# A change to a kernel

A Trainium2 kernel in raw Bass. Each change is traced through the code before it is run; then its result is given, and at the end why.

## The inputs

From the reference program:

~~~python
kernel_name = 'mk_conv_attn_hybrid_d2_conv_nchw96_f8f633'
~~~

The reference program's inputs, by name, type and shape:

~~~text
x: float32 [8, 96, 64, 64]
L0_conv_ln1_g: float32 [96]
L0_conv_ln1_b: float32 [96]
L0_conv_skip_scale: float32 [96]
L0_conv_ln2_g: float32 [96]
L0_conv_ln2_b: float32 [96]
L0_conv_skip_scale2: float32 [96]
L0_conv_in_proj_w: float32 [384, 96]
L0_conv_conv2d_w: float32 [192, 1, 3, 3]
L0_conv_conv2d_b: float32 [192]
L0_conv_x_proj_w: float32 [4, 38, 192]
L0_conv_dt_projs_w: float32 [4, 192, 6]
L0_conv_dt_projs_b: float32 [4, 192]
L0_conv_A_logs: float32 [768, 16]
L0_conv_Ds: float32 [768]
L0_conv_out_norm_g: float32 [192]
L0_conv_out_norm_b: float32 [192]
L0_conv_out_proj_w: float32 [96, 192]
L0_conv_cab_w1: float32 [32, 96, 3, 3]
L0_conv_cab_b1: float32 [32]
L0_conv_cab_w2: float32 [96, 32, 3, 3]
L0_conv_cab_b2: float32 [96]
L0_conv_ca_w1: float32 [3, 96, 1, 1]
L0_conv_ca_b1: float32 [3]
L0_conv_ca_w2: float32 [96, 3, 1, 1]
L0_conv_ca_b2: float32 [96]
L1_attn_Wqkv: float32 [96, 288]
L1_attn_bqkv: float32 [288]
L1_attn_Wff: float32 [96, 96]
L1_attn_bff: float32 [96]
L1_ffn_W1: float32 [384, 96]
L1_ffn_b1: float32 [384]
L1_ffn_W2: float32 [96, 384]
L1_ffn_b2: float32 [96]
~~~

## The kernel

This version passes the check below. Parts that the changes do not touch are left out, as marked.

~~~python
import concourse.bass as bass
import numpy as np
from concourse import mybir
from contextlib import ExitStack
F32 = mybir.dt.float32
BF16 = mybir.dt.bfloat16
F16 = mybir.dt.float16
F8 = mybir.dt.float8e5
ALU = mybir.AluOpType
ACT = mybir.ActivationFunctionType
AX_X = mybir.AxisListType.X
NB, C, H, W = 8, 96, 64, 64
L = H * W
DI = 2 * C
DA = 128
DR = DI - DA
# ... lines 17 to 26 left out
HID = 4 * C
MT = HID // 128
SQ3 = 3
EPS = 1e-5
CH = 512
NCH = L // CH
RPC = CH // W
SC = 1024
NSC = L // SC
PAD = W + 2
PE_TAPS = 5
HH = H // 2
POOL_ROWS = HH // 4
OWN_ROWS = HH // 4
SLOTS = 2
CREDIT = 4
RING = 7
CRING = 4
BRING = 2
SUMS_AT = ((11,), (12,), (13,), (14,), (15,), (), (0,), (1,), (2,), (3,), (4,), (5,), (6, 7), (8,), (9,), (10,))
OWN_FROM = 6
B_AHEAD = 4
# ... lines 49 to 62 stand in the diff
        ("conv_b", (2,)), ("conv_wr", (9,)), ("dt_b", (6,)), ("ln1", (2,)), ("on", (2, 2)),
        ("w_out", (2, C)), ("skip", (1,)), ("ln2", (2,)), ("cab1_b", (1,)), ("cab2_b", (1,)), ("skip2", (1,)), ("ca1", (SQ3,)), ("ca1_b", (1,)),
        ("ca2", (C,)), ("ca2_b", (1,)), ("wq_t", (C + 1,)), ("w_kv", (2 * C,)), ("w_ff", (C,)),
        ("bff_row", (C,)), ("b1", (MT,)), ("b2", (1,)),
        ("ident", (128,)), ("ones_c", (C,)), ("ones_di", (128,)), ("block3", (C,)), ("groups", (GROUPS,)),
        ("minus_ab", (2,)), ("heads", (C,)), ("shifts", (C,)), ("eps", (1,)), ("one", (1,)),
    ):
        cols[name] = (at, shape)
        at += int(np.prod(shape))
    return cols, at
def phase_columns():
    at, cols = 0, {}
    for name, shape in (("w_in", (512,)), ("w_x3", (NDIR, 3, XR3)), ("cab1", (3, C)), ("cab2", (3, C))):
        cols[name] = (at, shape)
        at += int(np.prod(shape))
    return cols, at
def setup_columns():
    at, cols = 0, {}
    for name, shape in (("conv_w", (9,)), ("a_log", (6, NS)), ("ds", (2, NDIR)), ("dt_w", (8, 128)), ("sel", (2, NS)), ("w1_t", (HID,)), ("w2_t", (MT, C))):
        cols[name] = (at, shape)
        at += int(np.prod(shape))
    return cols, at
def build(nc, x, weights, phase_weights, setup_weights, out, gate_dram, gn_dram):
# ... lines 86 to 123 left out
    def col(name, p=128, i=None):
        first, shape = cols[name]
        ap = wt[0:p, first:first + int(np.prod(shape))]
        if len(shape) == 2:
            ap = ap.rearrange("p (a b) -> p a b", a=shape[0])
        if len(shape) == 3:
            ap = ap.rearrange("p (a b c) -> p a b c", a=shape[0], b=shape[1])
        return ap if i is None else ap[:, i:i + 1]
# ... lines 132 to 154 left out
    gate_r = at("gate_r", [128, L // 2], F32, 4 * KB16)
    gn_work = at("gn_work", [C, 352], F32, C0 + 512 + 23552)
    conv_diag = at("conv_diag", [128, PE_TAPS, 128], F32, C0 + 512 + 20480)
    rest = at("rest", [PIECE, SLOTS, CH], F32, C0 + 512)
    ua = big("ua", 0)
    ur = big("ur", KB16)
    parts = at("parts", [XR3, NDIR, L], BF16, 2 * KB16)
    HALF = KB16 // 2
    conv_acc = at("conv_acc", [128, SC], F32, 5 * KB16)
    conv_tap = at("conv_tap", [128, 2, CH], F32, 5 * KB16 + SC * 4)
    ur_rows = at("ur_rows", [128, L // 2], F32, 2 * KB16 + HALF)
    ur_cols = at("ur_cols", [DR, W, HH], F32, 3 * KB16 + HALF)
    xf_nat = big("xf_nat", B0, XROWS)
    xf_col = [at(f"xf_col{i}", [XROWS, L // 2], F32, o) for i, o in enumerate((C0 + 512 + 12288, 5 * KB16 + HALF))]
    hi, mid, low = ([at(f"{n}{i}", [PIECE, L], BF16, o) for i, o in enumerate(where)]
                    for n, where in (("hi", (B1, 4 * KB16)), ("mid", (B1 + HALF, 4 * KB16 + HALF)),
                                     ("low", (C0 + 512 + 4096, 5 * KB16))))
    ya = big("ya", 4 * KB16)
    yr = big("yr", 5 * KB16)
    y5 = big("y5", 0)
    KB4 = SC * 4
    scan_place = iter(range(B0, B0 + 64 * KB4, KB4))
# ... lines 177 to 183 stand in the diff
    sqa = big("sqa", KB16)
    sqr = big("sqr", 2 * KB16, DR)
    rs = big("rs", 3 * KB16)
    gate_a2 = big("gate_a2", B0)
    gate_r2 = big("gate_r2", B1, DR)
    gn_2 = big("gn_2", B2, C)
    x1 = big("x1", KB16, C)
    cen2 = big("cen2", 2 * KB16, C)
    sq2 = big("sq2", 3 * KB16, C)
    rs2 = big("rs2", 0, C)
    cpad = at("cpad", [C, H + 2, W], F32, B0)
    hs = at("hs", [C, H + 2, W], F32, B1)
    cb = big("cb", 2 * KB16, C)
    side = big("side", B2, C)
    x_nat2 = big("x_nat2", C0 + 512 + 4096, C)
    small = at("small", [128, 128], F32, C0)
    post_w = at("post_w", [128, n_pcols - post_col], F32, C0 + 512 + 20480)
    x2 = x1
    cen3 = big("cen3", 3 * KB16, C)
    sq3 = big("sq3", 0, C)
    rs3 = big("rs3", 5 * KB16, C)
    tn = big("tn", 4 * KB16, C + 1)
    kv = at("kv", [128, GROUPS, 2 * C], F32, B0)
    kv_m = at("kv_m", [C, C], F32, B2)
    m_sb = at("m_sb", [C, C], F32, B2 + 512)
    f_sb = at("f_sb", [C + 1, C], F32, B2 + 1024)
    x3 = big("x3", 2 * KB16, C)
    KB1 = CH * 2
    h16 = at("h16", [128, 2, MT, CH], F16, B0)
    h16b = at("h16b", [128, 2, MT, CH], F16, B0 + 6 * KB1)
    h8 = at("h8", [128, 2, MT, CH], F8, B0 + 12 * KB1)
    y16 = at("y16", [C, 2, CH], F16, B0 + 15 * KB1)
    y16b = at("y16b", [C, 2, CH], F16, B0 + 17 * KB1)
    q1 = at("q1", [C, 2, CH], F8, B0 + 19 * KB1)
    setup = at("setup", [128, n_scols], F32, 0)
    dt_r = at("dt_r", [XR3, 8, 128], F32, KB16)
    w_x3_sb = at("w_x3_sb", [128, post_col - x3_col], F32, 2 * KB16)
    w_x3_up = at("w_x3_up", [128, post_col - x3_col], F32, 3 * KB16)
    with ExitStack() as ctx:
        ps2 = [ctx.enter_context(nc.psum_tensor(f"ps{i}", [128, SC], F32)) for i in range(4)]
        ps = [[t[:, s * CH:(s + 1) * CH] for s in range(SLOTS)] for t in ps2]
        setup_names = """w_loaded setup_act setup_dve setup_pool""".split()
# ... lines 226 to 233 stand in the diff
        yr_copied on_mean_mm on_centered on_squared on_var_mm on_log on_rsqrt on_unit sq_added gated
        out_mm x1_ready ln2_mean_mm ln2_centered ln2_squared ln2_var_mm ln2_log ln2_rsqrt ln2_unit
        cpad_zero ln2_ready hs_zero cab1_mm sides_out side_mm gelu_out cab2_mm cb_out pooled
        pool_mm pool_mean ca1_mm ca1_out ca2_mm ca_ready x_back x1_skipped x2_ready t1_mean_mm t1_centered t1_squared
        t1_var_mm t1_log t1_rsqrt tn_ready tn_one kv_mm kv_copied kvt_mm kvt_out m_mm m_out f_mm f_out
        attn_mm x3_ready t2_mean_mm t2_centered t2_squared t2_var_mm t2_log t2_rsqrt q1_ready h_mm
        h_half h_biased h_quant y_mm y_half y_biased y_ready stored last_stored""".split()
        names = setup_names + prep_names + post_names
        S = {n: ctx.enter_context(nc.semaphore(n)) for n in names}
        xv = x.rearrange("b c h w -> b c (h w)")
        xt = x.rearrange("b c h w -> b (c h w)").rearrange("b (g p c) -> (b g) p c", p=128, c=C)
        ov = out.rearrange("b c h w -> b c (h w)")
        def load_nat(sp, b, nat_in):
            sp.dma_start(x_nat[:, :], xv[b]).then_inc(nat_in, 16)
# ... lines 248 to 256 stand in the diff
                group_part(dve, j)
            group_moments(dve)
        def group_part(dve, j):
            dve.bn_stats(gn_work[:, 8 * j:8 * j + 6], x_nat[:, j * CH:(j + 1) * CH]).then_inc(S["gn_stats"], 1)
        def group_moments(dve):
            dve.wait_ge(S["gn_stats"], NCH)
            stats = gn_work[:, 0:64].rearrange("p (j s) -> p j s", s=8)[:, :, 0:6]
            dve.bn_aggr(gn_work[:, 64:66], stats).then_inc(S["gn_dve"], 1)
        def group_mean(pe):
            pe.wait_ge(S["gn_dve"], 1)
            pe.matmul(gn_bank[0:C, 0:1], col("block3", C), gn_work[:, 64:65], start=True, stop=True)\
              .then_inc(S["mean_mm"], 1)
        def group_second(dve):
            dve.wait_ge(S["mean_mm"], 1)
            dve.tensor_tensor(gn_work[:, 66:67], gn_work[:, 64:65], gn_bank[0:C, 0:1], ALU.subtract)\
               .then_inc(S["gn_dve"], 1)
            dve.wait_ge(S["gn_dve"], 2)
            dve.scalar_tensor_tensor(gn_work[:, 67:68], gn_work[:, 66:67], gn_work[:, 66:67], gn_work[:, 65:66],
                                     ALU.mult, ALU.add).then_inc(S["gn_dve"], 1)
            dve.wait_ge(S["gn_dve"], 3)
            dve.tensor_copy(gn_work[:, 128:224], gn_work[:, 64:65].broadcast_to([C, C])).then_inc(S["gn_dve"], 1)
            dve.tensor_copy(gn_work[:, 256:352], gn_work[:, 67:68].broadcast_to([C, C])).then_inc(S["gn_dve"], 1)
# ... lines 279 to 283 left out
        def group_root(act):
            act.wait_ge(S["gn_mm"], 1)
            act.activation(gn_scale[:, :], gn_bank[0:C, 64:96], ACT.Ln, bias=col("eps", C)).then_inc(S["gn_act"], 1)
            act.wait_ge(S["gn_act"], 1)
            act.activation(gn_scale[:, :], gn_scale[:, :], ACT.Exp, scale=-0.5).then_inc(S["gn_act"], 1)
# ... lines 289 to 292 left out
        with nc.Block() as block:
# ... lines 294 to 303 left out
            def _(act):
                act.wait_ge(S["w_loaded"], 80 + 16 * GROUPS)
                ln_exp_tables(act)
                group_root(act)
                nc.scalar.activation(a_neg[:, :, :], scol(setup, "a_log"), ACT.Exp).then_inc(S["setup_act"], 1)
            @block.vector
            def _(dve):
# ... lines 311 to 315 left out
                low, up = col("ident")[:, 0:DR], col("ident")[:, DR:128]
                nc.vector.tensor_tensor(fold_w[:, 0:DR], low, up, ALU.add)
                nc.vector.tensor_tensor(fold_w[:, DR:128], low, up, ALU.add)
                for half in range(2):
                    nc.vector.tensor_copy(sel[:, :, half * 128:half * 128 + 128],
                                          scol(setup, "sel", XR3)[:, half, :].unsqueeze(2).broadcast_to([XR3, NS, 128]))
# ... lines 322 to 331 left out
                for i in range(2):
                    nc.vector.tensor_scalar(d_diag[:, i, :], col("ident"), d_sum[:, i:i + 1], None, ALU.mult)
# ... lines 334 to 368 left out
        def sl(j):
            return slice(j * CH, (j + 1) * CH)
        def rows(j, by=0):
            return slice(j * RPC + by, j * RPC + by + RPC)
# ... lines 373 to 392 left out
        def ln_root(act, j, bank, var_mm, root, logged, done, p=C):
            act.wait_ge(var_mm, j + 1)
            act.activation(root[:, sl(j)], bank[0:p, :], ACT.Ln, bias=col("eps", p)).then_inc(logged, 1)
            act.wait_ge(logged, j + 1)
            act.activation(root[:, sl(j)], root[:, sl(j)], ACT.Exp, scale=-0.5).then_inc(done, 1)
# ... lines 398 to 400 left out
        def prep_a(img):
            bank = dict(zip(("turn0", "turn1", "mean", "za", "var", "halo", "xi", "mix"), sum(ps, [])))
            with nc.Block() as block:
# ... lines 404 to 412 left out
                def _(pool):
                    pool.memset(pad_a[:, :, :], 0.0).then_inc(S["pads_zero"], 1)
                    pool.memset(pad_r[:, :, :], 0.0).then_inc(S["pads_zero"], 1)
                    for t in range(PE_TAPS):
                        pool.tensor_tensor(conv_diag[:, t, :], col("ident"), conv_w[:, t:t + 1].broadcast_to([128, 128]),
                                           ALU.mult)
                @block.scalar
                def _(act):
                    ln_exp_tables(act)
                    def affine(j):
                        act.wait_ge(S["ln1_unit"], j + 1)
                        act.activation(cen1[:, sl(j)], cen1[:, sl(j)], ACT.Identity, bias=col("ln1", C, 1),
                                       scale=col("ln1", C, 0)).then_inc(S["ln1_ready"], 1)
                    def z_out(j):
                        act.wait_ge(S["za_mm"], j + 1)
                        act.copy(gate_a[:, sl(j)], bank["za"]).then_inc(S["za_out"], 1)
                        act.wait_ge(S["mix_mm"], j + 1)
                        p = slice(DR, 128) if j < NCH // 2 else slice(0, DR)
                        act.copy(gate_r[p, sl(j % (NCH // 2))], bank["mix"][p, :]).then_inc(S["zr_out"], 1)
# ... lines 432 to 436 left out
                def _(dve):
                    def normalise(j):
                        four = lambda ap: ap.rearrange("p (g t) -> p g t", g=4)
                        scale = gn_scale[:, 4 * j:4 * j + 4].unsqueeze(2).broadcast_to([C, 4, 128])
# ... lines 441 to 446 left out
                        dve.tensor_tensor(four(gn_t[:, sl(j)]), four(bank[f"turn{j % 2}"][0:C, :]), scale, ALU.mult)\
# ... lines 448 to 451 left out
                    def x_out(j):
# ... lines 453 to 457 left out
                        p = slice(0, DR) if j < NCH // 2 else slice(DR, 128)
# ... lines 459 to 470 left out
                def _(pe):
                    w_in = w_in_sb[0:C, :]
                    def turn(j):
                        wait_free(pe, S["gn_scaled"], j, 2)
                        for q in range(4):
                            mm = pe.transpose(bank[f"turn{j % 2}"][0:C, q * 128:(q + 1) * 128], x_tok[:, 4 * j + q, :],
                                              col("ident"))
                        mm.then_inc(S["x_turned"], 1)
                    def in_proj(j):
# ... lines 480 to 490 left out
                        if j == NCH // 2:
                            pe.matmul(bank["halo"][:, 0:W], up, cen1[:, j * CH - W:j * CH], start=True, stop=True)
                            pe.matmul(bank["halo"][:, W:2 * W], low, cen1[:, j * CH:j * CH + W], start=True, stop=True)\
# ... lines 494 to 515 left out
        def prep_b():
# ... lines 517 to 520 left out
            with nc.Block() as block:
                @block.sync
                def _(sp):
# ... lines 524 to 531 left out
                    sp.dma_start(half_of[:, :, 0:HH], ur_cols[:, :, :]).then_inc(S["ur_in"], 16)
                    sp.dma_start(ur[0:DR, 0:L // 2], ur_rows[0:DR, :]).then_inc(S["ur_in"], 16)
                    sp.dma_start(ur[0:DR, L // 2:L], ur_rows[DR:128, :]).then_inc(S["ur_in"], 16)
                    sp.wait_ge(S["xp_hi"], NCH)
                    for g in range(2):
                        to_parts(sp, 0, 0, g, hi).then_inc(S["parts_in"], 16)
                        to_parts_dt(sp, 0, 0, g, hi).then_inc(S["parts_in"], 16)
                    sp.wait_ge(S["xp_out"], NCH)
                    for g in range(2):
                        for kind in range(2):
                            to_rows(sp, 0, 0, g, kind).then_inc(S["bc_stored"], 16)
                    sp.wait_ge(S["xp_mid"], NCH)
                    for g in range(2):
                        to_parts(sp, 0, 1, g, mid).then_inc(S["parts_in"], 16)
                        to_parts_dt(sp, 0, 1, g, mid).then_inc(S["parts_in"], 16)
                    sp.wait_ge(S["xp_low"], NCH)
                    for g in range(2):
                        to_parts(sp, 0, 2, g, low).then_inc(S["parts_in"], 16)
                        to_parts_dt(sp, 0, 2, g, low).then_inc(S["parts_in"], 16)
                    sp.wait_ge(S["xp_out"], NCH + NCH // 2)
                    for g in range(2):
                        for kind in range(2):
                            to_rows(sp, 1, 0, g, kind).then_inc(S["bc_stored"], 16)
                    sp.wait_ge(S["gates_stored"], 48)
                    sp.wait_ge(S["bc_stored"], 8 * 16)
                    sp.wait_ge(S["parts_in"], 12 * 16)
                @block.gpsimd
                def _(pool):
                    def tap_times(t):
                        tap = pad_r[:, t // 3:t // 3 + POOL_ROWS, t % 3:t % 3 + W]
                        pool.tensor_scalar(rc(conv_tap[:, t % 2, :] if t else conv_acc[:, 0:CH]), tap,
# ... lines 563 to 565 left out
                    for t in range(1, 9):
# ... lines 567 to 571 left out
                        pool.tensor_tensor(conv_acc[:, 0:CH], conv_acc[:, 0:CH], conv_tap[:, t % 2, :], ALU.add)\
                            .then_inc(S["conv_sum"], 1)
                    pool.wait_ge(S["ur_in"], 48)
                    pool.wait_ge(S["xp_mm"], NCH)
                    for k in (1, 3):
                        pool.memset(parts[0:6 * NS, k, :], 0.0).then_inc(S["parts_zero"], 1)
                @block.tensor
                def _(pe):
                    for i in range(NCH // SLOTS):
                        wait_free(pe, S["u_ready"], i, len(conv_ring))
                        for s in range(SLOTS):
                            j = i * SLOTS + s
                            for t in range(PE_TAPS):
                                mm = pe.matmul(conv_bank(i)[:, s * CH:(s + 1) * CH], conv_diag[:, t, :],
                                               pad_a[:, rows(j, t // 3), t % 3:t % 3 + W],
                                               start=(t == 0), stop=(t == PE_TAPS - 1))
                        mm.then_inc(S["conv_mm"], 1)
                    def project_a(i):
                        o, j = divmod(i, NCH)
                        if i >= 2 * SLOTS:
                            pe.wait_ge(S["xp_rest"], i - 2 * SLOTS + 1)
                            pe.wait_ge(S["xp_out"], i - 2 * SLOTS + 1)
# ... lines 594 to 600 left out
                    def project_r(i):
                        o, j = divmod(i, NCH)
                        if i == NCH:
                            pe.wait_ge(S["ur_in"], 48)
# ... lines 605 to 608 left out
                        pe.matmul(xp_bank[i % (2 * SLOTS)], weight, src, start=False, stop=True)\
                          .then_inc(S["xp_mm"], 1)
# ... lines 611 to 620 left out
                def _(act):
                    def u_out(i):
                        act.wait_ge(S["conv_taps"], (9 - PE_TAPS) * (i + 1))
                        act.activation(ua[:, i * SC:(i + 1) * SC], conv_bank(i)[:, :], ACT.Silu,
                                       bias=col("conv_b", 128, 0)).then_inc(S["u_ready"], 1)
# ... lines 626 to 630 left out
                    def ur_out(src, first, count):
                        bias = col("conv_b", 128, 1)
                        act.activation(ur_rows[:, first * W:(first + count) * W], src, ACT.Silu, bias=bias)
                        turned = ur_cols[:, :, :].rearrange("p w h -> p h w")[:, first:first + count, :]
                        act.activation(turned, rc(src[0:DR, :]), ACT.Silu, bias=bias[0:DR, :])
                        here = ur[DR:128, :].rearrange("p (w h) -> p h w", h=H)[:, HH + first:HH + first + count, :]
                        return act.activation(here, rc(src[DR:128, :]), ACT.Silu, bias=bias[DR:128, :])
# ... lines 638 to 652 left out
                    def take(i):
# ... lines 654 to 656 left out
                        act.wait_ge(S["xp_mm"], i + 1)
                        act.copy(hi[o][:, sl(j)], xp_bank[i % (2 * SLOTS)][0:PIECE, :]).then_inc(S["xp_hi"], 1)
                        xf = xf_nat[:, sl(j)] if o == 0 else xf_col[j // 4][:, sl(j % 4)]
                        act.copy(xf, xp_bank[i % (2 * SLOTS)][0:XROWS, :]).then_inc(S["xp_out"], 1)
                    def middle(i):
                        o, j = divmod(i, NCH)
                        act.wait_ge(S["xp_rest"], i + 1)
                        act.copy(mid[o][:, sl(j)], rest[:, i % SLOTS, :]).then_inc(S["xp_mid"], 1)
# ... lines 665 to 670 left out
                def _(dve):
                    def r_tap(t, before=0):
                        if before:
                            acc, first, last = rc(conv_acc[:, CH:SC]), POOL_ROWS, POOL_ROWS + OWN_ROWS
# ... lines 675 to 705 left out
                    def remainder(i):
                        o, j = divmod(i, NCH)
                        dve.wait_ge(S["xp_hi"], i + 1)
                        dve.wait_ge(S["xp_out"], i + 1)
                        if i >= SLOTS:
                            dve.wait_ge(S["xp_low"], i - SLOTS + 1)
                        dve.tensor_tensor(rest[:, i % SLOTS, :], xp_bank[i % (2 * SLOTS)][0:PIECE, :],
                                          hi[o][:, sl(j)], ALU.subtract).then_inc(S["xp_rest"], 1)
                    def lowest(i):
                        o, j = divmod(i, NCH)
                        dve.wait_ge(S["xp_mid"], i + 1)
                        dve.tensor_tensor(low[o][:, sl(j)], rest[:, i % SLOTS, :], mid[o][:, sl(j)], ALU.subtract)\
                           .then_inc(S["xp_low"], 1)
# ... lines 719 to 723 left out
        def scan():
            pb, pc, py = ps2[0:2], ps2[2], ps2[3]
            def chunk_at(T, c):
                return c if T < 3 else NSC - 1 - c
            def span(first, n):
                return slice(first, first + n)
# ... lines 730 to 735 left out
            def part_cols(at, k, q, own=slice(0, XR3)):
                return parts[own, k, span(at * SC + q * CH, CH)]
# ... lines 738 to 749 left out
            with nc.Block() as block:
                @block.sync
                def _(sp):
# ... lines 753 to 761 left out
                    def steps(T, c, previous, following):
                        g = c + T * NSC
                        at = chunk_at(T, c)
                        if T == 0 and following[0] == 1:
                            sp.wait_ge(S["bc_stored"], 12 * 16)
                        for n in range(NS):
# ... lines 768 to 774 left out
                            if n + B_AHEAD - NS in POOLED and following:
                                spread_b(following[0], chunk_at(*following), g + 1,
                                         POOLED.index(n + B_AHEAD - NS))
                    def late(i):
                        if i < 4:
                            to_rows(sp, 1, 1, i // 2, i % 2).then_inc(S["bc_stored"], 16)
                        else:
                            p = (i - 4) // 4
                            which = to_parts if i % 2 == 0 else to_parts_dt
                            which(sp, 1, p, i // 2 % 2, (hi, mid, low)[p]).then_inc(S["parts_in"], 16)
                    def spread_b(T, at, g, i):
                        sp.wait_ge(S["dbu_pooled"], g * NP + i - BRING + 1 + CREDIT)
                        spread_row(T, at, 0, POOLED[i], b_sb[:, i % BRING, :], f"b_in_{i % BRING}")
                    for i in range(sum(m < B_AHEAD for m in POOLED)):
                        spread_b(0, 0, 0, i)
                    each_chunk(steps)
                @block.tensor
                def _(pe):
                    pe.sem_inc(S["summed"], CREDIT)
                    def spread(T, at, bank, n):
                        first = (0, 128, 64)[T % 3]
                        own = slice(0, 3 * NS) if T == 0 else slice(0, XR3)
                        for q in range(2):
                            mm = pe.matmul(bank[:, q * CH:(q + 1) * CH], sel[own, n, first:first + 128],
                                           part_cols(at, 2 * (T // 3), q, own), start=True, stop=True)
                        return mm
                    def pre_dt(T, at):
                        ways = [(2 * (T // 3) + T % 3,) * 2] if T % 3 < 2 else \
                            [(2 * (T // 3) + h, 4 + 2 * (T // 3) + h) for h in range(2)]
                        own = slice(6 * NS, XR3) if T == 0 else slice(0, XR3)
                        for q in range(2):
                            for i, (k, w) in enumerate(ways):
                                for p in range(3):
                                    mm = pe.matmul(pc[:, q * CH:(q + 1) * CH], dt_w[own, p, w, :],
# ... lines 809 to 833 stand in the diff
                        pe.wait_ge(S["weighted"], g * NS + n + 1 + CREDIT)
                        for q in range(2):
                            mm = pe.matmul(py[:, q * CH:(q + 1) * CH], col("ident"),
                                           state[:, slot(g, n), q * CH:(q + 1) * CH],
                                           start=(n == 0), stop=False)
                        mm.then_inc(S["summed"], 1)
                        if n == NS - 1:
                            add_y(g // NSC, chunk_at(g // NSC, g % NSC)).then_inc(S["y_summed"], 1)
                    def add_y(T, at):
                        old = (ua, None, ur, ya, None, yr)[T]
                        for q in range(2):
                            o = py[:, q * CH:(q + 1) * CH]
                            if T % 3 == 1:
                                by_col = ya[:, :].rearrange("p (h w) -> p w h", w=W)[:, rows(2 * at + q), :]
                                mm = pe.matmul(rc(o), col("ident"), by_col, start=False, stop=True)
                            else:
                                mm = pe.matmul(o, d_diag[:, T // 2, :] if T in (0, 2) else col("ident"),
                                               old[:, sl(2 * at + q)], start=False, stop=True)
                        return mm
                    def steps(T, c, previous, following):
                        g = c + T * NSC
                        at = chunk_at(T, c)
                        for n in range(NS):
                            if n not in POOLED:
                                pe.wait_ge(S["scanned"], g * NS + n - 1 + CREDIT)
                                spread(T, at, pb[n % 2], n).then_inc(S["b_mm"], 1)
                            for m in SUMS_AT[n]:
                                if n >= OWN_FROM:
                                    add_up(g, m)
                                elif previous:
                                    add_up(g - 1, m)
                            if n == PRE_AT and following:
                                next_at = chunk_at(*following)
                                pe.wait_ge(S["delta_ready"], g + 1)
                                pe.wait_ge(S["du_ready"], g + 1)
# ... lines 869 to 891 stand in the diff
                        if g == 0:
                            act.wait_ge(S["parts_in"], 24 * 16)
                            act.wait_ge(S["bc_stored"], 12 * 16)
                        act.wait_ge(S["y_summed"], g + 1)
                        if T == 5:
                            act.copy(y5[0:DR, span(at * SC, SC)], py[0:DR, :])
                            by_row = y5[DR:128, :].rearrange("p (h w) -> p h w", w=W)
                            last = act.copy(by_row[:, :, span(at * (SC // H), SC // H)],
                                            py[DR:128, :].rearrange("p (w h) -> p h w", h=H))
                        else:
                            last = act.copy(chunk(yr if T == 2 else ya, T, at), like(py[:, :], T))
                        last.then_inc(S["y_taken"], 1)
                    def carry_on(T, g, n):
# ... lines 905 to 929 stand in the diff
                        act.copy(delta[:, :], pc[:, :]).then_inc(S["delta_ready"], 1)
                    def steps(T, c, previous, following):
                        g = c + T * NSC
                        for n in range(NS):
                            if n == 0:
                                act.wait_ge(S["delta_ready"], g + 1)
                            act.wait_ge(S["scanned"], g * NS + n - 1 + CREDIT)
                            act.activation(pb[n % 2][:, :] if n in POOLED else decay[:, n % 2, :], delta[:, :], ACT.Exp,
                                           scale=a_neg[:, T, n:n + 1]).then_inc(S["decayed"], 1)
                            if n > 0:
                                carry_on(T, g, n - 1)
                            elif previous:
                                carry_on(previous[0], g - 1, NS - 1)
                            if n == Y_AT and previous:
# ... lines 944 to 969 stand in the diff
                @block.vector
                def _(dve):
                    dve.sem_inc(S["scanned"], CREDIT)
# ... lines 973 to 979 stand in the diff
                    def steps(T, c, previous, following):
                        g = c + T * NSC
                        after = (following[0], chunk_at(*following)) if following else None
                        way = slice(None, None, 1 if T < 3 else -1)
                        fresh = c == 0
                        for n in range(NS):
                            if n in POOLED:
                                dve.wait_ge(S["dbu_pooled"], g * NP + POOLED.index(n) + 1 + CREDIT)
                                rate, what = pb[n % 2][:, way], dbu[:, POOLED.index(n) % BRING, way]
                            else:
                                dve.wait_ge(S["b_mm"], g * (NS - NP) + sum(m not in POOLED for m in range(n + 1)))
                                if n == 0:
                                    dve.wait_ge(S["du_ready"], g + 1)
                                dve.tensor_tensor(pb[n % 2][:, :], pb[n % 2][:, :], du[:, :], ALU.mult)\
                                   .then_inc(S["dbu_ready"], 1)
                                dve.wait_ge(S["dbu_ready"], g * (NS - NP) + sum(m not in POOLED for m in range(n + 1)))
                                rate, what = decay[:, n % 2, way], pb[n % 2][:, way]
                            if n == NS - 1 and after:
                                next_du(*after, g + 1)
                            dve.wait_ge(S["decayed"], g * NS + n + 1)
                            if g * NS + n >= RING:
                                dve.wait_ge(S["summed"], g * NS + n - RING + 1 + CREDIT)
                            if not fresh:
                                dve.wait_ge(S["carried"], (g - 1) * NS + n + 1 + CREDIT)
# ... lines 1004 to 1010 stand in the diff
                def _(pool):
                    pool.sem_inc(S["weighted"], CREDIT)
                    pool.sem_inc(S["dbu_pooled"], CREDIT)
                    def times_b(T, c, i):
                        g = c + T * NSC
                        pool.wait_ge(S["du_ready"], g + 1)
                        pool.wait_ge(S[f"b_in_{i % BRING}"], b_landed(T, c, i))
                        last = POOLED[i - BRING] if i >= BRING else POOLED[i - BRING] - NS
                        pool.wait_ge(S["scanned"], g * NS + last + 1 + CREDIT)
                        pool.tensor_tensor(dbu[:, i % BRING, :], b_sb[:, i % BRING, :], du[:, :], ALU.mult)\
                            .then_inc(S["dbu_pooled"], 1)
                    def steps(T, c, previous, following):
                        g = c + T * NSC
                        for n in range(NS):
                            if n + 2 in POOLED:
                                times_b(T, c, POOLED.index(n + 2))
                            pool.wait_ge(S["carried"], g * NS + n + 1 + CREDIT)
                            pool.wait_ge(S[f"c_in_{n % CRING}"], c_landed(T, c, n))
                            pool.tensor_tensor(state[:, slot(g, n), :], state[:, slot(g, n), :], c_sb[:, n % CRING, :],
                                               ALU.mult).then_inc(S["weighted"], 1)
                    each_chunk(steps)
        def post(img, b):
# ... lines 1033 to 1038 left out
            with nc.Block() as block:
                @block.sync
                def _(sp):
                    for part, here in ((slice(0, FIRST * CH), "back_first"), (slice(FIRST * CH, L), "back_in")):
# ... lines 1043 to 1049 left out
                    following = (b + 1) % NB
                    sp.wait_ge(S["x1_skipped"], NCH)
                    load_nat(sp, following, S["x_nat_in"])
                    sp.wait_ge(S["side_mm"], NCH)
                    load_tok(sp, following, S["x_tok_in"])
                    for i in range(STORES):
                        sp.wait_ge(S["y_ready"], NCH // STORES * (i + 1))
                        part = slice(i * L // STORES, (i + 1) * L // STORES)
# ... lines 1058 to 1062 left out
                def _(pe):
# ... lines 1064 to 1084 left out
                    def cab1(j):
# ... lines 1086 to 1091 left out
                        for t in range(3):
                            mm = pe.matmul(bank[f"cab1_{j % 2}"][0:C, :], phase_col(post_w, "cab1", C)[:, t, :],
                                           cpad[:, rows(j, t), :], start=(t == 0), stop=(t == 2))
                        mm.then_inc(S["cab1_mm"], 1)
# ... lines 1096 to 1102 left out
                    def cab2(j):
# ... lines 1104 to 1108 left out
                        for t in range(3):
                            mm = pe.matmul(bank[f"cab2_{j % 2}"][0:C, :], phase_col(post_w, "cab2", C)[:, t, :],
                                           hs[:, rows(j, t), :], start=(t == 0), stop=(t == 2))
                        mm.then_inc(S["cab2_mm"], 1)
# ... lines 1113 to 1120 left out
                    def pooled_mean():
                        pe.wait_ge(S["pooled"], NCH + 5)
                        pe.wait_ge(S["ln2_log"], NCH)
                        for t, sums in enumerate((17, 16, 18)):
                            mm = pe.matmul(bank["ca1"][0:C, 0:1], phase_col(post_w, "cab2", C)[:, t, :],
                                           small[0:C, sums:sums + 1], start=(t == 0), stop=(t == 2))
                        mm.then_inc(S["pool_mm"], 1)
                    def kv_proj(j):
# ... lines 1129 to 1132 left out
                        for i in (2 * j, 2 * j + 1):
                            wait_free(pe, S["kv_copied"], i, 2)
                            for q in range(2):
                                t = 2 * i + q
                                mm = pe.matmul(bank[f"kv{i % 2}"][:, q * 2 * C:(q + 1) * 2 * C],
                                               tn[:, t * 128:(t + 1) * 128], col("w_kv", C + 1),
                                               start=True, stop=True)
                            mm.then_inc(S["kv_mm"], 1)
                    def kv_sum(j):
                        pe.wait_ge(S["kv_copied"], 2 * j + 2)
                        for t in range(4 * j, 4 * j + 4):
                            mm = pe.matmul(bank["kvt"][0:C, 0:C], kv[:, t, C:2 * C], kv[:, t, 0:C],
                                           start=(t == 0), stop=(t == GROUPS - 1))
                        if j == NCH - 1:
                            mm.then_inc(S["kvt_mm"], 1)
# ... lines 1148 to 1180 left out
                    def back(j):
                        pe.wait_ge(S["h_quant"], j + 1)
                        wait_free(pe, S["y_half"], j)
                        for m in range(MT):
                            mm = pe.matmul(bank["y"][0:C, :], w2_q[:, m, :], h8[:, j % 2, m, :],
                                           start=(m == 0), stop=(m == MT - 1))
                        mm.then_inc(S["y_mm"], 1)
# ... lines 1188 to 1194 left out
                def _(act):
                    ln_exp_tables(act)
                    def yr_copy(j):
                        act.wait_ge(S["yr_mm"], j + 1)
                        act.copy(yrc[:, sl(j)], bank[f"yr{j % 2}"][0:DR, :]).then_inc(S["yr_copied"], 1)
# ... lines 1200 to 1203 left out
                    def ln2_affine(j):
                        act.wait_ge(S["ln2_unit"], j + 1)
                        act.activation(cpad[:, rows(j, 1), :], rc(cen2[:, sl(j)]), ACT.Identity,
                                       bias=col("ln2", C, 1), scale=col("ln2", C, 0)).then_inc(S["ln2_ready"], 1)
                    def gelu(j):
# ... lines 1209 to 1211 left out
                        for i in range(3):
                            dst, src = (slice(1, W), slice(0, W - 1)) if i == 0 else \
                                (slice(0, W), slice(0, W)) if i == 1 else (slice(0, W - 1), slice(1, W))
                            last = act.activation(hs[32 * i:32 * i + 32, rows(j, 1), dst],
                                                  rc(bank[f"sum{j % 2}"][32 * i:32 * i + 32, :])[:, :, src],
                                                  ACT.Gelu, bias=col("cab1_b")[32 * i:32 * i + 32, :])
                        last.then_inc(S["gelu_out"], 1)
                    def cab2_out(j):
                        act.wait_ge(S["cab2_mm"], j + 1)
                        act.activation(cb[:, sl(j)], bank[f"cab2_{j % 2}"][0:C, :], ACT.Identity,
                                       bias=col("cab2_b", C)).then_inc(S["cb_out"], 1)
                    def mean_out():
                        act.wait_ge(S["pool_mm"], 1)
                        act.activation(small[0:C, 19:20], bank["ca1"][0:C, 0:1], ACT.Identity,
                                       bias=col("cab2_b", C), scale=1.0 / L).then_inc(S["pool_mean"], 1)
                    def squeezed():
                        act.wait_ge(S["ca1_mm"], 1)
                        act.activation(small[0:SQ3, 30:31], bank["ca1"][0:SQ3, 8:9], ACT.Relu,
                                       bias=col("ca1_b", SQ3)).then_inc(S["ca1_out"], 1)
                    def excited():
                        act.wait_ge(S["ca2_mm"], 1)
                        act.activation(small[0:C, 31:32], bank["ca2"][0:C, 0:1], ACT.Sigmoid,
                                       bias=col("ca2_b", C)).then_inc(S["ca_ready"], 1)
                        ln_exp_tables(act)
                    def kv_copy(j):
                        for i in (2 * j, 2 * j + 1):
                            act.wait_ge(S["kv_mm"], i + 1)
                            act.copy(kv[:, 2 * i:2 * i + 2, :],
# ... lines 1240 to 1256 left out
                    act.copy(m_sb[:, :], bank["m"][0:C, 0:C]).then_inc(S["m_out"], 1)
                    def half(j):
                        if j >= 2:
                            act.wait_ge(S["h_biased"], j - 1)
                        for m in range(MT):
                            act.wait_ge(S["h_mm"], j * MT + m + 1)
                            act.copy(h16[:, j % 2, m, :], bank[f"h{m}"]).then_inc(S["h_half"], 1)
                    def y_half(j):
# ... lines 1265 to 1267 left out
                        act.copy(y16[:, j % 2, :], bank["y"][0:C, :]).then_inc(S["y_half"], 1)
                    staggered((2, lambda j: ln_square(act, j, cen3, S["t2_centered"], sq3, S["t2_squared"])),
                              (3, lambda j: ln_root(act, j, bank["t2_var"], S["t2_var_mm"], rs3, S["t2_log"],
                                                    S["t2_rsqrt"])),
                              (5, half), (7, y_half))
# ... lines 1273 to 1292 left out
                def _(dve):
# ... lines 1294 to 1325 left out
                    def sides(j):
# ... lines 1327 to 1330 left out
                        for i in range(3):
                            dst, src = (slice(1, W), slice(0, W - 1)) if i == 0 else \
                                (slice(0, W), slice(0, W)) if i == 1 else (slice(0, W - 1), slice(1, W))
# ... lines 1334 to 1422 left out
def pack(inputs):
# ... lines 1424 to 1452 left out
    for k in range(NDIR):
        half = slice(DR * (k % 2), DR * (k % 2) + DR)
        T, TR = 3 * (k // 2) + k % 2, 3 * (k // 2) + 2
        for p in range(3):
            dt0 = 6 * NS + p * RANK
            to_rows = [(k - k % 2 + i, (k % 2) * 3 * NS + p * NS, RANK + i * NS, NS) for i in range(2)]
            for st, row0, from0, count in to_rows + [(k, dt0, 0, RANK)]:
                wk = g["x_proj_w"][k, from0:from0 + count]
                wx[:, st, k % 2, row0:row0 + count] = wk[:, :DA].T
                wx[half, st, 2, row0:row0 + count] = wk[:, DA:].T
            dtw[dt0:dt0 + RANK, k, :] = g["dt_projs_w"][k, :DA].T
            dtw[dt0:dt0 + RANK, 4 + k, half] = g["dt_projs_w"][k, DA:].T
        a6[:, T], a6[half, TR] = al[k, :DA], al[k, DA:]
        b6[:, T], b6[half, TR] = db[k, :DA], db[k, DA:]
        d2[:, 0, k], d2[half, 1, k // 2] = ds[k, :DA], ds[k, DA:]
    put("w_x3", wx)
    put("a_log", a6)
    put("dt_b", b6)
# ... lines 1471 to 1501 left out
    put("ident", eye)
# ... lines 1503 to 1513 left out
    put("one", _np.full((128, 1), 1.0))
# ... lines 1515 to 1533 left out
~~~

## The check

Each version is built for the chip and then run in the instruction-level simulator with its race detector on. The run must end, and the outputs must be finite and agree with the reference within bounds. A version can fail by a data race, a semaphore race, a deadlock, NaN or inf, wrong values, a read of memory that it has not written, or a refusal by the build. The simulator fills memory that was never written with NaN and refuses most reads of bytes that still belong to an earlier tile.

## Change 1, to the kernel above

~~~diff
--- before.py
+++ after.py
@@ -49,14 +49,12 @@
 POOLED = (2, 5, 7, 10, 13, 15)
 NP = len(POOLED)
 PRE_AT = 2
-TERMS_AT = (5, 10, 13)
 Y_AT = 5
-LN_AT = 7
 CAB1_AT, SUM_AT, CAB2_AT, CA_AT, X2_AT = 8, 12, 18, 22, 25
 GN_AT = 17
 FIRST = 2
 STORES = 4
-LN_EXP_SET = 6
+LN_EXP_SET, SOFTPLUS_SET = 6, 24
 def column_map():
     at, cols = 0, {}
     for name, shape in (
@@ -177,7 +175,7 @@
     def scan_buf(name, ring=None):
         first = [next(scan_place) for _ in range(ring or 1)][0]
         return at(name, [128, SC] if ring is None else [128, ring, SC], F32, first)
-    delta, du, relu_v, zexp = map(scan_buf, ("delta", "du", "relu_v", "zexp"))
+    delta, du = map(scan_buf, ("delta", "du"))
     decay, state, c_sb, b_sb, dbu = (scan_buf(n, r) for n, r in (("decay", 2), ("state", RING), ("c_sb", CRING),
                                                                  ("b_sb", BRING), ("dbu", BRING)))
     yrc = big("yrc", 5 * KB16, DR)
@@ -226,8 +224,7 @@
         prep_names = """w_in_loaded x_turned gn_scaled gn_ready ln1_mean_mm ln1_centered ln1_squared ln1_var_mm ln1_log
         ln1_rsqrt ln1_unit ln1_ready pads_zero xi_mm xi_out mix_mm xr_out za_mm za_out zr_out halo_mm
         gn_stored gates_ready gates_stored conv_mm conv_taps u_ready conv_r conv_p conv_sum ur_ready
-        ur_in xp_mm xp_hi xp_out xp_rest xp_mid xp_low parts_zero bc_stored parts_in pre_mm dt_abs
-        dt_relu dt_exp dt_first dt_ln dt_one dt_rest delta_sum delta_ready du_ready b_mm decayed dbu_ready
+        ur_in xp_mm xp_hi xp_out xp_rest xp_mid xp_low parts_zero bc_stored parts_in pre_mm delta_made delta_ready du_ready b_mm decayed dbu_ready
         dbu_pooled scanned carried weighted summed y_summed y_taken c_in_0 c_in_1 c_in_2 c_in_3 b_in_0
         b_in_1""".split()
         post_names = """x_nat_in x_tok_in gn_stats gn_dve mean_mm gn_mm gn_act scales_ready back_first back_in yr_mm
@@ -248,9 +245,11 @@
         def load_tok(sp, b, tok_in):
             for g in range(GROUPS):
                 sp.dma_start(x_tok[:, g, :], xt[b * GROUPS + g]).then_inc(tok_in, 16)
+        def tables(act, which):
+            act.add_instruction(mybir.InstLoadActFuncSet(name=nc.get_next_instruction_name(),
+                                                         act_func_set_id=which, ins=[], outs=[]))
         def ln_exp_tables(act):
-            act.add_instruction(mybir.InstLoadActFuncSet(name=nc.get_next_instruction_name(),
-                                                         act_func_set_id=LN_EXP_SET, ins=[], outs=[]))
+            tables(act, LN_EXP_SET)
         gn_bank = ps[3][1]
         def group_stats(dve):
             for j in range(NCH):
@@ -809,25 +808,6 @@
                                                    part_cols(at, k, q, own), start=(i == 0 and p == 0),
                                                    stop=(i == len(ways) - 1 and p == 2))
                         mm.then_inc(S["pre_mm"], 1)
-                    def sum_exp(g):
-                        pe.wait_ge(S["dt_relu"], g + 1)
-                        pe.wait_ge(S["dt_exp"], g + 1)
-                        for q in range(2):
-                            half = slice(q * CH, (q + 1) * CH)
-                            pe.matmul(pc[:, half], col("ident"), zexp[:, half], start=True, stop=False)
-                            mm = pe.matmul(pc[:, half], col("ident"), relu_v[:, half], start=False, stop=False)
-                        mm.then_inc(S["dt_first"], 1)
-                    def sum_ln(g):
-                        pe.wait_ge(S["dt_ln"], g + 1)
-                        for q in range(2):
-                            half = slice(q * CH, (q + 1) * CH)
-                            pe.matmul(pc[:, half], col("ident"), relu_v[:, half], start=False, stop=False)
-                    def sum_rest(g):
-                        pe.wait_ge(S["dt_rest"], g + 1)
-                        for q in range(2):
-                            half = slice(q * CH, (q + 1) * CH)
-                            mm = pe.matmul(pc[:, half], col("ident"), zexp[:, half], start=False, stop=True)
-                        mm.then_inc(S["delta_sum"], 1)
                     def add_up(g, n):
                         if n == 0:
                             pe.wait_ge(S["y_taken"], g + CREDIT)
@@ -869,23 +849,12 @@
                                 if g == NSC - 1:
                                     pe.wait_ge(S["parts_in"], 24 * 16)
                                 pre_dt(following[0], next_at)
-                            if following:
-                                if n == TERMS_AT[0]:
-                                    sum_exp(g + 1)
-                                if n == TERMS_AT[1]:
-                                    sum_ln(g + 1)
-                                if n == TERMS_AT[2]:
-                                    sum_rest(g + 1)
                     pre_dt(0, 0)
-                    sum_exp(0)
-                    sum_ln(0)
-                    sum_rest(0)
                     each_chunk(steps)
                     for n in range(SUMS_AT[0][0], NS):
                         add_up(6 * NSC - 1, n)
                 @block.scalar
                 def _(act):
-                    ln_exp_tables(act)
                     for q in ("carried", "y_taken"):
                         act.sem_inc(S[q], CREDIT)
                     def take_y(T, at, g):
@@ -905,25 +874,12 @@
                         last = SC - 1 if T < 3 else 0
                         act.wait_ge(S["scanned"], g * NS + n + 1 + CREDIT)
                         act.copy(carry[:, n:n + 1], state[:, slot(g, n), last:last + 1]).then_inc(S["carried"], 1)
-                    def softplus_abs(T, g):
-                        bias = col("dt_b", 128, T)
+                    def softplus(T, g):
+                        tables(act, SOFTPLUS_SET)
                         act.wait_ge(S["pre_mm"], g + 1)
-                        act.activation(zexp[:, :], pc[:, :], ACT.Abs, bias=bias).then_inc(S["dt_abs"], 1)
-                    def softplus_relu(T, g):
-                        act.activation(relu_v[:, :], pc[:, :], ACT.Relu, bias=col("dt_b", 128, T))\
-                           .then_inc(S["dt_relu"], 1)
-                    def softplus_exp(g):
-                        act.wait_ge(S["dt_abs"], g + 1)
-                        act.activation(zexp[:, :], zexp[:, :], ACT.Exp, scale=-1.0).then_inc(S["dt_exp"], 1)
-                    def softplus_ln(g):
-                        act.wait_ge(S["dt_first"], g + 1)
-                        act.activation(relu_v[:, :], zexp[:, :], ACT.Ln, bias=col("one")).then_inc(S["dt_ln"], 1)
-                    def softplus_one(g):
-                        act.activation(zexp[:, :], zexp[:, :], ACT.Identity, bias=col("one")).then_inc(S["dt_one"], 1)
-                    def softplus_rest(g):
-                        act.wait_ge(S["dt_one"], g + 1)
-                        act.activation(zexp[:, :], zexp[:, :], ACT.Identity, bias=col("one"), scale=-1.0)\
-                           .then_inc(S["dt_rest"], 1)
+                        act.activation(pc[:, :], pc[:, :], ACT.Softplus, bias=col("dt_b", 128, T))\
+                           .then_inc(S["delta_made"], 1)
+                        ln_exp_tables(act)
                     def delta_out(g):
                         act.wait_ge(S["du_ready"], g + 1)
                         act.wait_ge(S["decayed"], g * NS)
@@ -944,26 +900,11 @@
                                 take_y(previous[0], chunk_at(*previous), g - 1)
                             if following:
                                 if n == PRE_AT + 1:
-                                    softplus_abs(following[0], g + 1)
-                                if n == PRE_AT + 2:
-                                    softplus_relu(following[0], g + 1)
-                                    softplus_exp(g + 1)
-                                if n == LN_AT:
-                                    softplus_ln(g + 1)
-                                if n == LN_AT + 1:
-                                    softplus_one(g + 1)
-                                if n == LN_AT + 2:
-                                    softplus_rest(g + 1)
+                                    softplus(following[0], g + 1)
                                 if n == NS - 1:
                                     delta_out(g + 1)
-                    softplus_abs(0, 0)
-                    softplus_relu(0, 0)
-                    softplus_exp(0)
-                    softplus_ln(0)
-                    softplus_one(0)
-                    softplus_rest(0)
-                    act.wait_ge(S["du_ready"], 1)
-                    act.copy(delta[:, :], pc[:, :]).then_inc(S["delta_ready"], 1)
+                    softplus(0, 0)
+                    delta_out(0)
                     each_chunk(steps)
                     carry_on(5, 6 * NSC - 1, NS - 1)
                     take_y(5, 0, 6 * NSC - 1)
@@ -973,7 +914,7 @@
                     def u_of(T, at):
                         return chunk(ur if T % 3 == 2 else ua, T, at)
                     def next_du(T, at, g):
-                        dve.wait_ge(S["delta_sum"], g + 1)
+                        dve.wait_ge(S["delta_made"], g + 1)
                         dve.wait_ge(S["dbu_pooled"], g * NP + CREDIT)
                         dve.tensor_tensor(like(du[:, :], T), like(pc[:, :], T), u_of(T, at), ALU.mult)\
                            .then_inc(S["du_ready"], 1)
@@ -1004,7 +945,7 @@
                             dve.tensor_tensor_scan(state[:, slot(g, n), way], rate, what,
                                                    0.0 if fresh else carry[:, n:n + 1], ALU.mult, ALU.add)\
                                .then_inc(S["scanned"], 1)
-                    dve.wait_ge(S["delta_sum"], 1)
+                    dve.wait_ge(S["delta_made"], 1)
                     dve.tensor_tensor(du[:, :], pc[:, :], u_of(0, 0), ALU.mult).then_inc(S["du_ready"], 1)
                     each_chunk(steps)
                 @block.gpsimd
~~~

### Trace

1. The diff, hunk by hunk.
 a. Constants: TERMS_AT and LN_AT go; SOFTPLUS_SET = 24 arrives; LN_EXP_SET stays 6.
 b. `scan_buf`: relu_v and zexp go, so every scan buffer after `du` moves down by 2 × 4 KiB.
 c. Semaphore names: dt_abs, dt_relu, dt_exp, dt_first, dt_ln, dt_one, dt_rest and delta_sum go; delta_made is new.
 d. `tables(act, which)` is new and `ln_exp_tables` calls it.
 e. PE: sum_exp, sum_ln and sum_rest go with their three call places and the three start calls.
 f. ACT: the load at the start of scan goes. Six softplus functions become one, in place on `pc` (ps2[2], two banks).
 g. ACT steps: one `softplus` at n == 3; the start becomes `softplus(0, 0)` and `delta_out(0)`.
 h. DVE: both waits on delta_sum become waits on delta_made.

2. Names. Do removed names still have users? Every printed use of relu_v, zexp, the dt_* semaphores, TERMS_AT and LN_AT stands on a minus line. `S["delta_made"]` is created from prep_names, as delta_sum was. `col("dt_b", 128, T)` is an existing column. The count of semaphores falls by seven.

3. Buffer shift. Old offsets from B0 in KiB: delta 0, du 4, relu_v 8, zexp 12, decay 16–24, state 24–52, c_sb 52–68, b_sb 68–76, dbu 76–84. New: delta 0, du 4, decay 8–16, state 16–44, c_sb 44–60, b_sb 60–68, dbu 68–76. The new range lies inside the old one. Could a transfer that is open in scan read a place that is now written sooner? The `late` transfers read hi[1], mid[1] and low[1], placed at 4·KB16, 4·KB16+HALF and 5·KB16, and `to_rows(sp, 1, 1, ...)` belongs to the column half, whose buffer is at 5·KB16+HALF; none is based on B0. The sources of order 0, in B1 and past C0, were read by DMAs that prep_b's sync awaits before it ends: `bc_stored` 8·16, `parts_in` 12·16 and `gates_stored` 48. Scan starts after that block. No new overlap shows.

4. The first chunk by hand. PE: `pre_dt(0, 0)` writes both banks of pc, the first matmul of each half with start=True and the last with stop=True; pre_mm becomes 1. ACT: loads set 24, waits pre_mm ≥ 1, writes pc in place, delta_made = 1, loads set 6. DVE: waits delta_made ≥ 1, reads pc, du_ready = 1. ACT: `delta_out(0)` waits du_ready ≥ 1 and decayed ≥ 0, the latter true at once, then copies pc to delta; delta_ready = 1. Each step has its producer ahead of it, so the start does not block.

5. Is the copy from pc ordered after the activation that wrote it, both on ACT? The issue order alone would not be trusted, but du_ready ≥ 1 comes from a DVE instruction that waited for delta_made, which fires on completion of the activation. That chain closes the read after write. ACT and DVE also never read pc together, because the copy waits for the DVE read to end, so there is no bank collision.

6. A middle trip, g = 5. PE at n = 2 waits delta_ready ≥ 6 and du_ready ≥ 6, then pre_dt overwrites pc. The last readers of chunk 5's pc are the copy that gave delta_ready 6 and the multiply that gave du_ready 6, so the overwrite is ordered. pre_mm becomes 7. ACT at n = 3 calls `softplus(T, 6)`, which waits pre_mm ≥ 7 and makes delta_made 7. DVE at n = NS-1 runs next_du with g = 6 and waits delta_made ≥ 7. ACT at n = NS-1 runs `delta_out(6)`, waits du_ready ≥ 7 and decayed ≥ 6·NS, which its own NS exps of chunk 5 have reached. The delta overwrite is thus after all its readers.

7. Does the earlier write of pc by ACT meet something on PE? The removed sums were the only other writers of pc; between pre_dt at n = 2 and the next chunk's pre_dt PE writes pb and py only. pb are ps2[0] and ps2[1], py is ps2[3]: other banks.

8. Waits lost with the PE blocks: dt_relu, dt_exp, dt_ln and dt_rest guarded relu_v and zexp, which no longer exist; dt_relu and dt_exp also held the sums' overwrite of pc behind ACT's Abs and Relu reads of pc, and that overwrite is removed too. The du overwrite is still guarded by dbu_pooled and by DVE's own sequence around it, both unchanged.

9. Deadlock at n = 3. ACT waits for pre_mm while PE's n = 2 step may stand in add_up(g-1, 13), needing weighted, which needs carried of (g-1, 13). ACT gave that increment one chunk earlier. PE's `scanned` wait at n = 1 needs the scan of (g, 0) minus credit, which needs decayed of n = 0, also issued. The loop is open. Last chunk: `following` is empty, so neither PE nor ACT nor DVE makes another term; 24 increments of pre_mm meet 24 of delta_made.

10. Operand legality. ACT reads and writes PSUM in fp32; the bias is a [128,1] fp32 column. The old code already read pc at 1024 columns from ACT, and `decay` for POOLED n already writes pb at 1024 columns. Matmul bits: ACT writes do not change has_written, and the next pre_dt starts with start=True, so nothing stale is added.

11. Tables. Is a function run under the wrong set? Softplus sits between a load of 24 and a load of 6; the Exp after it finds set 6, and Copy appears in every set. The removed load at scan's start is replaced by the one that ends softplus(0, 0), before the first Exp. ScalarE is strict FIFO by the Trainium skill's TensorE page, so loads stay in place among activations. That id 24 holds Softplus is not shown; the Trainium skill does not say. Sets in use (ln/exp, silu, gelu, sigmoid, softplus) stay under the limit of 8.

12. Values. The old form was relu(x) + ln(1+z) with z − ((1+z) − 1) added as a rounding correction. The new one is a direct function with the bias inside; mathematically the same. If computed as ln(1+exp) in fp32, the absolute error is about 6e-8, small against deltas of ordinary size. Large x is not indicated. No NaN source appears.

13. Weighing. The riskiest new access is the in-place activation of pc, closed by pre_mm before it, delta_made before DVE and du_ready before the copy. What remains is whether set 24 and Softplus are accepted by the build and simulator and are accurate enough; no printed line contradicts it. The forecast is a pass.

Verdict before the run: it passes the check (chance of passing: 77 in 100).

### Result

The version passed the check. It also gave the right result on a Trainium2 chip.

## Why change 1 passed

A near version failed with a data race:

~~~text
PsumBankConflict: PSUM bank conflict (core 0): Activation READ(ps2) and the earlier DVE READ(ps2) both use PSUM bank 4, partitions 0-31, and nothing orders them: the earlier instruction is DVE instruction #180 and engine Activation is only synchronized with DVE instructions through #179.
Prior Instruction I-6498 : DVE TensorTensor wait:S[delta_made]>=1 out=[dt.float32@du_101_set:[[1024, 128], [1, 1024]]] in=[dt.float32@ps2_set:[[1024, 128], [1, 1024]], dt.float32@ua_81_set:[[4096, 128], [1, 1024]]] op=AluOpType.mult  update:S[du_ready]++1
[cut]
~~~

From that version to this one:

~~~diff
--- before.py
+++ after.py
@@ -882,5 +882,5 @@
                         ln_exp_tables(act)
                     def delta_out(g):
-                        act.wait_ge(S["delta_made"], g + 1)
+                        act.wait_ge(S["du_ready"], g + 1)
                         act.wait_ge(S["decayed"], g * NS)
                         act.copy(delta[:, :], pc[:, :]).then_inc(S["delta_ready"], 1)
~~~

The place most easily broken is the second read of `pc` on the Activation engine. `softplus` writes `pc` in place and raises `delta_made`. DVE then reads `pc` for `du`, and `delta_out` copies `pc` to `delta`. Both reads become ready at the same increment. The kernel keeps them apart with `act.wait_ge(S["du_ready"], g + 1)`, because `du_ready` rises only when the DVE multiply completes. That wait also orders the copy after the activation, since DVE had waited for `delta_made`.

The near version waited for `delta_made` there. Its message names the DVE TensorTensor with `wait:S[delta_made]>=1` that reads ps2, and an Activation read of ps2 in bank 4, synchronized only through DVE instruction #179, not #180. The Activation instruction is cut from the message, but the earlier read is the DVE multiply of the first chunk, and the only Activation read of `pc` after it that no wait on `du_ready` orders is the copy in `delta_out(0)`. The deciding rule is the PSUM page's, and the message applies it: two engines may not use one bank × quadrant at once, read against read included.

The parent's start had its own `act.wait_ge(S["du_ready"], 1)`. This change replaces that with `delta_out(0)`, which carries the same wait. The next overwrite of `pc` is closed by the PE waits on `delta_ready` and `du_ready`. The result also shows that set 24 with Softplus is accepted and accurate enough for the check.

The trace in hindsight. The forecast was right. Step 5 decided it: it tied the copy to `du_ready` and said that ACT and DVE never read `pc` together, which is the pair the near version's message shows. Step 9 is false in "PE's `scanned` wait at n = 1 needs the scan of (g, 0) minus credit, which needs decayed of n = 0". The wait is `g * NS + n - 1 + CREDIT`, and CREDIT is added at the start by `dve.sem_inc`, so it needs g·NS scans, the last being (g-1, 15), and hence the decay of that step. The loop stays open. Step 3 is incomplete in "The sources of order 0, in B1 and past C0": `xf_nat`, the order 0 copy that `take` writes, is placed at B0, where the scan buffers lie. Its conclusion stands, since the order 0 `to_rows` transfers are among those that `bc_stored` 8·16 awaits. Step 11 left the content of set 24 open, and step 12 guessed the accuracy of Softplus; the result settles the accuracy for the check's inputs.

To carry over. When an in-place activation in PSUM replaces a longer chain, check that two engines which then read the result are ordered against each other and not only after the writer, since on trn2 two reads of one bank and quadrant collide too.
